# A change to a kernel

A Trainium2 kernel in Tile for eight cores. Each change is traced through the code before it is run; then its result is given, and at the end why.

## The inputs

From the reference program:

~~~python
kernel_name = 'mk_seq_postln_d1_jaxref_r4_1a40e1'
~~~

The reference program's inputs, by name, type and shape, before any split over the cores:

~~~text
L0_attn_x: bfloat16 [1, 4096, 256]
L0_attn_wq: bfloat16 [64, 256]
L0_attn_wk: bfloat16 [64, 256]
L0_attn_wv: bfloat16 [64, 256]
L0_attn_wo: bfloat16 [256, 64]
L0_ffn_w1_w: bfloat16 [1024, 256]
L0_ffn_w1_s: bfloat16 [1024]
L0_ffn_w2_w: bfloat16 [1024, 256]
L0_ffn_w2_s: bfloat16 [1024]
L0_ffn_h1_w: bfloat16 [1024, 1024]
L0_ffn_h1_s: bfloat16 [1024]
L0_ffn_h2_w: bfloat16 [1024, 1024]
L0_ffn_h2_s: bfloat16 [1024]
L0_ffn_w3_w: bfloat16 [256, 1024]
L0_ffn_w3_s: bfloat16 [256]
~~~

## The kernel

This version passes the check below.

~~~python
import math
from contextlib import ExitStack
import concourse.bass as bass
from concourse import mybir
from concourse.libnrt import PhysicalAddress, get_dma_mask_from_physical, logical_to_physical_core_id
BF = mybir.dt.bfloat16
F32 = mybir.dt.float32
ACT = mybir.ActivationFunctionType
ALU = mybir.AluOpType
ENG = mybir.EngineType
ALL8 = ("core_a", "core_b", "hbm")
GROUPS = [list(range(8))]
EPS = 1e-5
EPS_COLUMNS = (0.0184326171875, 0.047119140625)
PIECES = [(0, 2), (2, 1), (3, 1)]
PARTS = [(0, [1, 2, 3, 4, 5, 6, 7]), (1, [1, 2, 3, 4, 5, 6, 7]), (2, [1, 2]), (2, [3, 4, 5, 6]), (2, [7])]
def input_shard_spec():
    return {
        "L0_attn_x": (None, ALL8, None),
        "L0_ffn_w1_w": (ALL8, None),
        "L0_ffn_w2_w": (ALL8, None),
        "L0_ffn_h1_w": (ALL8, None),
        "L0_ffn_h2_w": (ALL8, None),
        "L0_ffn_w3_w": (None, ALL8),
    }
def kernel(tc, ins, outs):
    nc = tc.nc
    with ExitStack() as ctx:
        _body(ctx, tc, nc, ins, outs[0])
def _body(ctx, tc, nc, ins, out):
    sb = ctx.enter_context(tc.sbuf_pool(name="sb", bufs=1))
    hp = ctx.enter_context(tc.sbuf_pool(name="hp", bufs=3))
    ps = ctx.enter_context(tc.psum_pool(name="ps", bufs=1))
    banks = ps.tile([128, 8, 512], F32, name="banks")
    def bank(i, dt=F32):
        return banks[:, i, :] if dt == F32 else banks[:, i, :].bitcast(dt)
    def tile(name, shape, dt=BF):
        return sb.tile(shape, dt, name=name, tag=name)
    x_sb = tile("x_sb", [128, 4, 256])
    wkv = tile("wkv", [128, 256])
    wq = tile("wq", [64, 256])
    wo = tile("wo", [128, 2, 64])
    w12 = tile("w12", [128, 2, 256])
    h1n = tile("h1n", [128, 1024])
    h2n = tile("h2n", [128, 1024])
    w3n = tile("w3n", [128, 2, 128])
    sc_in = tile("sc_in", [34, 128])
    w3sc = tile("w3sc", [128, 2])
    nc.sync.dma_start(out=x_sb[:], in_=ins["L0_attn_x"][0, :, :].rearrange("(p t) e -> p t e", t=4))
    nc.sync.dma_start(out=wkv[0:64, :], in_=ins["L0_attn_wk"][:, :])
    nc.sync.dma_start(out=wkv[64:128, :], in_=ins["L0_attn_wv"][:, :])
    nc.sync.dma_start(out=wo[:], in_=ins["L0_attn_wo"].rearrange("(c p) d -> p c d", p=128))
    nc.sync.dma_start(out=wq[:], in_=ins["L0_attn_wq"][:, :])
    nc.sync.dma_start(out=w12[:, 0], in_=ins["L0_ffn_w1_w"][:, :])
    nc.sync.dma_start(out=w12[:, 1], in_=ins["L0_ffn_w2_w"][:, :])
    nc.sync.dma_start(out=h1n[:], in_=ins["L0_ffn_h1_w"][:, :])
    nc.sync.dma_start(out=h2n[:], in_=ins["L0_ffn_h2_w"][:, :])
    nc.sync.dma_start(out=w3n[:], in_=ins["L0_ffn_w3_w"].rearrange("(c p) k -> p c k", p=128))
    nc.sync.dma_start(out=w3sc[:], in_=ins["L0_ffn_w3_s"].rearrange("(c p) -> p c", p=128))
    for i, k in enumerate(["w1_s", "w2_s", "h1_s", "h2_s"]):
        nc.sync.dma_start(out=sc_in[i * 8 : i * 8 + 8, :], in_=ins["L0_ffn_" + k].rearrange("(m p) -> m p", p=128))
    e_all = tile("e_all", [128, 256])
    w12_all = tile("w12_all", [128, 8, 512])
    h1_all = tile("h1_all", [128, 8, 1024])
    h2_all = tile("h2_all", [128, 8, 1024])
    w3_all = tile("w3_all", [128, 8, 256])
    fins = [tile(f"fin{i}", [128, len(ranks), PIECES[p][1] * 256]) for i, (p, ranks) in enumerate(PARTS)]
    shared = [e_all[:], w12_all[:], h1_all[:], h2_all[:], w3_all[:]] + [f[:] for f in fins]
    ctx.enter_context(tc.manual_schedule(engines={ENG.PE, ENG.DVE, ENG.Activation, ENG.Pool}))
    zero = tile("zero", [128, 512])
    nc.vector.memset(zero[:], 0.0)
    eps = tile("eps", [128, 1], F32)
    nc.vector.memset(eps[:], EPS)
    mhalf = tile("mhalf", [128, 1], F32)
    nc.vector.memset(mhalf[:], -0.5)
    warm = tile("warm", [128, 1], F32)
    nc.scalar.activation(warm[:], eps[:], ACT.Sqrt)
    ident = tile("ident", [128, 128])
    nc.gpsimd.memset(ident[:], 0.0)
    nc.gpsimd.affine_select(out=ident[:], in_=ident[:], pattern=[[-1, 128]], compare_op=ALU.not_equal,
                            fill=1.0, base=0, channel_multiplier=1)
    nc.gpsimd.memset(sc_in[32:34, :], 0.0)
    cen = tile("cen", [128, 2, 256])
    nc.gpsimd.memset(cen[:], -1.0 / 256)
    for c in range(2):
        nc.gpsimd.affine_select(out=cen[:, c], in_=cen[:, c], pattern=[[-1, 256]], compare_op=ALU.not_equal,
                                fill=255.0 / 256, base=128 * c, channel_multiplier=1)
    wo_rep = tile("wo_rep", [128, 2, 4, 8, 16])
    for c in range(2):
        nc.gpsimd.tensor_copy(wo_rep[:, c], wo[:, c, :].rearrange("p (h o d) -> p h o d", h=4, o=1).to_broadcast([128, 4, 8, 16]))
    pid = nc.sync.partition_id()
    cc = ctx.enter_context(tc.collective(replica_groups=GROUPS, shared_outs=shared, sems=5 + len(PARTS)))
    def gather(sem, every, mine, repeat="R p f -> S p R f"):
        inc = cc.remote_dma_broadcast_einops(every[:], mine, remote_sem=sem, repeat=repeat)
        cc.wait_inc(sem, inc, acquire=[every[:]])
    def dummy(n, i):
        p = bank(i)
        for _ in range(n):
            nc.tensor.matmul(p, lhsT=zero[:, 0:128], rhs=zero[:], start=True, stop=True)
    dummy(5, 7)
    xT = tile("xT", [128, 2, 512])
    wkvT = tile("wkvT", [128, 2, 128])
    wqT = tile("wqT", [128, 2, 64])
    def x_transpose(t):
        p = bank(t, BF)
        for c in range(2):
            nc.tensor.transpose(p[:, c * 128 : (c + 1) * 128], x_sb[:, t, c * 128 : (c + 1) * 128], ident[:])
        copy = nc.vector.tensor_copy if t % 2 == 0 else nc.scalar.copy
        copy(xT[:, :, t * 128 : (t + 1) * 128], p[:, 0:256].rearrange("p (c r) -> p c r", c=2))
    x_transpose(0)
    x_transpose(1)
    p = bank(4, BF)
    for c in range(2):
        nc.tensor.transpose(p[:, c * 128 : (c + 1) * 128], wkv[:, c * 128 : (c + 1) * 128], ident[:])
    nc.vector.tensor_copy(wkvT[:], p[:, 0:256].rearrange("p (c k) -> p c k", c=2))
    x_transpose(2)
    x_transpose(3)
    kv = tile("kv", [128, 4, 128])
    def kv_rows(t, p):
        for c in range(2):
            nc.tensor.matmul(p, lhsT=xT[:, c, t * 128 : (t + 1) * 128], rhs=wkvT[:, c, :], start=(c == 0), stop=(c == 1))
    p = bank(6)
    kv_rows(0, p[:, 0:128])
    kv_rows(1, p[:, 128:256])
    nc.vector.tensor_copy(kv[:, 0:2], p[:, 0:256].rearrange("p (t k) -> p t k", t=2))
    p = bank(7)
    kv_rows(2, p[:, 0:128])
    nc.scalar.copy(kv[:, 2], p[:, 0:128])
    p = bank(4)
    kv_rows(3, p[:, 0:128])
    nc.scalar.copy(kv[:, 3], p[:, 0:128])
    p = bank(5, BF)
    for c in range(2):
        nc.tensor.transpose(p[:, c * 64 : (c + 1) * 64], wq[:, c * 128 : (c + 1) * 128], ident[0:64, 0:64])
    nc.scalar.copy(wqT[:], p[:, 0:128].rearrange("p (c k) -> p c k", c=2))
    for t in range(4):
        for hi in range(4):
            nc.tensor.matmul(banks[0:16, hi, 0:64], lhsT=kv[:, t, 64 + hi * 16 : 80 + hi * 16], rhs=kv[:, t, 0:64],
                             start=(t == 0), stop=(t == 3))
    e_sb = tile("e_sb", [16, 4, 64])
    nc.vector.tensor_copy(e_sb[:, 0:2], banks[0:16, 0:2, 0:64])
    nc.scalar.copy(e_sb[:, 2:4], banks[0:16, 2:4, 0:64])
    gather(cc.sems[0], e_all, e_sb[:].rearrange("p h a -> p (h a)"), "R p f -> S (R p) f")
    p12 = bank(7, BF)
    for w in range(2):
        for c in range(2):
            j = w * 2 + c
            nc.tensor.transpose(p12[:, j * 128 : (j + 1) * 128], w12[:, w, c * 128 : (c + 1) * 128], ident[:])
    w12_mine = tile("w12_mine", [128, 512])
    nc.scalar.copy(w12_mine[:], p12[:, 0:512])
    gather(cc.sems[1], w12_all, w12_mine[:])
    w3s = tile("w3s", [128, 2, 128])
    nc.gpsimd.tensor_tensor(w3s[:], w3n[:], w3sc[:].rearrange("p (c o) -> p c o", o=1).to_broadcast([128, 2, 128]), ALU.mult)
    woR = tile("woR", [128, 4, 256])
    for half in range(2):
        p = bank((4, 6)[half])
        for j in range(2):
            for c in range(2):
                nc.tensor.matmul(p[:, j * 256 : (j + 1) * 256], lhsT=wo_rep[:, c, half * 2 + j].rearrange("p r d -> p (r d)"),
                                 rhs=cen[:, c, :], start=(c == 0), stop=(c == 1))
        dst, src = woR[:, half * 2 : half * 2 + 2], p.rearrange("p (h e) -> p h e", h=2)
        if half == 0:
            nc.vector.tensor_scalar(dst, src, math.sqrt(3.0 / 64), None, ALU.mult)
        else:
            nc.scalar.mul(dst, src, math.sqrt(3.0 / 64))
    p = bank(5)
    for c in range(2):
        nc.tensor.matmul(p[0:64, :], lhsT=wqT[:, c, :], rhs=xT[:, c, :], start=(c == 0), stop=(c == 1))
    qT = tile("qT", [64, 512])
    nc.vector.tensor_copy(qT[:], p[0:64, :])
    y_ps = [bank(i) for i in (4, 7, 0, 1)]
    def y_from_x(t):
        for c in range(2):
            nc.tensor.matmul(y_ps[t][:, 0:256], lhsT=xT[:, c, t * 128 : (t + 1) * 128], rhs=cen[:, c, :],
                             start=(c == 0), stop=False)
    y_from_x(0)
    b_ps = [bank(2), bank(3)]
    b_sb = tile("b_sb", [64, 256])
    for i in range(2):
        for hi in range(4):
            nc.tensor.matmul(b_ps[i][0:64, 0:128], lhsT=e_all[:, hi * 64 : (hi + 1) * 64],
                             rhs=woR[:, hi, i * 128 : (i + 1) * 128], start=(hi == 0), stop=(hi == 3))
    nc.vector.tensor_copy(b_sb[:, 0:128], b_ps[0][0:64, 0:128])
    nc.scalar.copy(b_sb[:, 128:256], b_ps[1][0:64, 0:128])
    def y_from_attention(t, o, n):
        nc.tensor.matmul(y_ps[t][:, o : o + n], lhsT=qT[:, t * 128 : (t + 1) * 128], rhs=b_sb[:, o : o + n],
                         start=False, stop=(o + n == 256))
    y_from_x(1)
    for o in (0, 128):
        for t in (0, 1):
            y_from_attention(t, o, 128)
    h1_ps = bank(6, BF)
    for k in range(8):
        nc.tensor.transpose(h1_ps[:, k * 128 : (k + 1) * 128], h1n[:, k * 128 : (k + 1) * 128], ident[:])
    for t in (2, 3):
        y_from_x(t)
    for t in (2, 3):
        y_from_attention(t, 0, 256)
    s_ps = bank(3, BF)[:, 512:546]
    nc.tensor.transpose(s_ps, sc_in[:], ident[0:34, 0:34])
    h2_ps = bank(5, BF)
    def h2_transposes(ks):
        for k in ks:
            nc.tensor.transpose(h2_ps[:, k * 128 : (k + 1) * 128], h2n[:, k * 128 : (k + 1) * 128], ident[:])
    h2_transposes(range(2))
    x1T = tile("x1T", [128, 2, 512])
    y_sb = tile("y_sb", [128, 2, 256])
    diag = tile("diag", [128, 2, 128])
    x1 = tile("x1", [128, 4, 256])
    mv = tile("mv", [128, 4, 2], F32)
    sd = tile("sd", [128, 4], F32)
    rs = tile("rs", [128, 4], F32)
    scale = tile("scale", [128, 32], F32)
    def squares(t):
        junk = hp.tile([128, 256], BF, name="junk")
        nc.scalar.activation(junk[:], y_ps[t][:, 0:256], ACT.Square, scale=1.0 / 16, accum_out=mv[:, t, 1:2])
    def statistics(t):
        st = hp.tile([128, 6], F32, name="st")
        nc.vector.bn_stats(st[:], y_ps[t][:, 0:256])
        return st
    def moments(t, st):
        nc.vector.bn_aggr(mv[:, t, :], st[:])
    def scaled(t, engine):
        if engine is nc.vector:
            nc.vector.tensor_scalar(x1[:, t], y_ps[t][:, 0:256], rs[:, t : t + 1], None, ALU.mult)
        else:
            nc.scalar.mul(x1[:, t], y_ps[t][:, 0:256], rs[:, t : t + 1])
    def transposes(pair):
        if pair == 0:
            for t in range(2):
                for c in (1, 0):
                    nc.tensor.matmul(banks[:, 2 + t, c * 128 : (c + 1) * 128], lhsT=y_sb[:, t, c * 128 : (c + 1) * 128],
                                     rhs=diag[:, t], start=True, stop=True)
        else:
            for c in (1, 0):
                for t in range(2):
                    nc.tensor.transpose(bank(c, BF)[:, t * 128 : (t + 1) * 128], x1[:, 2 + t, c * 128 : (c + 1) * 128], ident[:])
    def x1T_copies(pair, copies):
        for c in (1, 0):
            if pair == 0:
                for t in range(2):
                    copies[t](x1T[:, c, t * 128 : (t + 1) * 128], banks[:, 2 + t, c * 128 : (c + 1) * 128])
            else:
                copies[c](x1T[:, c, 256:512], bank(c, BF)[:, 0:256])
    h = tile("h", [128, 8, 512])
    up_banks = [4, 7, 2, 3, 6, 4, 7, 0, 1, 2, 3, 6, 4, 7, 0, 1]
    def up_matmuls(half, m):
        p = bank(up_banks[half * 8 + m]).rearrange("p (w r) -> p w r", w=2)
        for w, c in ((0, 1), (1, 1), (0, 0), (1, 0)):
            nc.tensor.matmul(p[:, w], lhsT=w12_all[:, m, (w * 2 + c) * 128 : (w * 2 + c + 1) * 128],
                             rhs=x1T[:, c, half * 256 : half * 256 + 256], start=(w == 0 and c == 1), stop=(w == 1 and c == 0))
        return p
    def up_gate(half, m, p):
        s = hp.tile([128, 256], BF, name="silu")
        nc.scalar.activation(s[:], p[:, 0], ACT.Silu, scale=scale[:, m : m + 1])
        nc.vector.scalar_tensor_tensor(h[:, m, half * 256 : half * 256 + 256], p[:, 1], scale[:, 8 + m : 9 + m], s[:],
                                       ALU.mult, ALU.mult)
    h1_mine = tile("h1_mine", [128, 1024])
    x1e = tile("x1e", [128, 2, 129])
    nc.gpsimd.memset(x1e[:, 0, 128:129], EPS_COLUMNS[0])
    nc.gpsimd.memset(x1e[:, 1, 128:129], EPS_COLUMNS[1])
    squares(0)
    squares(1)
    for t in range(2):
        nc.vector.tensor_copy(y_sb[:, t], y_ps[t][:, 0:256])
    nc.scalar.activation(sd[:, 0:2], mv[:, 0:2, 1], ACT.Sqrt, bias=eps[:])
    nc.vector.reciprocal(rs[:, 0:2], sd[:, 0:2])
    nc.vector.tensor_scalar(diag[:, 0], ident[:], rs[:, 0:1], None, ALU.mult)
    nc.scalar.mul(diag[:, 1], ident[:], rs[:, 1:2])
    st = statistics(2)
    transposes(0)
    w3_ps = bank(0)[:, 256:512]
    for c in range(2):
        nc.tensor.matmul(w3_ps, lhsT=w3s[:, c, :], rhs=cen[:, c, :], start=(c == 0), stop=(c == 1))
    h2_transposes(range(2, 8))
    x1T_copies(0, (nc.vector.tensor_copy, nc.scalar.copy))
    moments(2, st)
    nc.scalar.activation(warm[:], eps[:], ACT.Silu)
    w3_mine = tile("w3_mine", [128, 256])
    st = statistics(3)
    nc.vector.tensor_copy(w3_mine[:], w3_ps)
    moments(3, st)
    nc.vector.tensor_scalar(sd[:, 2:4], mv[:, 2:4, 1], EPS, None, ALU.add)
    nc.vector.tensor_copy(scale[:], s_ps[:, 0:32])
    nc.vector.tensor_copy(h1_mine[:], h1_ps)
    nc.gpsimd.tensor_tensor(rs[:, 2:4], sd[:, 2:4], mhalf[:].to_broadcast([128, 2]), ALU.pow)
    gather(cc.sems[2], h1_all, h1_mine[:])
    gather(cc.sems[4], w3_all, w3_mine[:])
    scaled(3, nc.vector)
    up = [up_matmuls(0, m) for m in range(5)]
    up_gate(0, 0, up[0])
    scaled(2, nc.scalar)
    nc.gpsimd.tensor_copy(x1e[:, :, 0:128], x1[:, 3].rearrange("p (c e) -> p c e", c=2))
    transposes(1)
    up_gate(0, 1, up[1])
    x1T_copies(1, (nc.vector.tensor_copy, nc.scalar.copy))
    up_gate(0, 2, up[2])
    up_gate(0, 3, up[3])
    up_gate(0, 4, up[4])
    for t in range(2):
        nc.gpsimd.tensor_scalar(x1[:, t], y_sb[:, t], rs[:, t : t + 1], None, ALU.mult)
    for m in range(5, 8):
        up_gate(0, m, up_matmuls(0, m))
    h2_mine = tile("h2_mine", [128, 1024])
    for m in range(8):
        up_gate(1, m, up_matmuls(1, m))
        if m in (1, 4):
            o = (m // 4) * 512
            nc.vector.tensor_copy(h2_mine[:, o : o + 512], h2_ps[:, o : o + 512])
    gather(cc.sems[3], h2_all, h2_mine[:])
    g1 = tile("g1", [128, 8, 512])
    def mid(m):
        p = bank((2, 3, 6, 4)[m % 4])
        for k in range(8):
            nc.tensor.matmul(p, lhsT=h1_all[:, m, k * 128 : (k + 1) * 128], rhs=h[:, k], start=(k == 0), stop=(k == 7))
        nc.scalar.activation(g1[:, m], p, ACT.Gelu, scale=scale[:, 16 + m : 17 + m])
    for m in range(8):
        mid(m)
    g2 = tile("g2", [128, 8, 512])
    o_sb = tile("o_sb", [128, 4, 256])
    fout = out[0].rearrange("(r p t) e -> p r t e", r=8, p=128)
    def low(piece, m):
        t0, n = PIECES[piece]
        rows = slice(t0 * 128, (t0 + n) * 128)
        p = bank(m % 4)
        for k in range(8):
            nc.tensor.matmul(p[:, 0 : n * 128], lhsT=h2_all[:, m, k * 128 : (k + 1) * 128], rhs=g1[:, k, rows],
                             start=(k == 0), stop=(k == 7))
        nc.scalar.activation(g2[:, m, rows], p[:, 0 : n * 128], ACT.Gelu, scale=scale[:, 24 + m : 25 + m])
    def down(t, last):
        cols = slice(t * 128, (t + 1) * 128)
        y, n = (banks[:, 4:6, 0:129], 128) if last else (banks[:, 6 + t % 2 : 7 + t % 2, 0:256], 256)
        parts = [(y[:, i, 0:n], i * n) for i in range(256 // n)]
        if last:
            for i in range(2):
                nc.tensor.matmul(y[:, i], lhsT=ident[:], rhs=x1e[:, i], start=True, stop=False)
        for k in range(8):
            for p, o in parts:
                nc.tensor.matmul(p, lhsT=g2[:, k, cols], rhs=w3_all[:, k, o : o + n], start=(k == 0 and not last), stop=(k == 7))
        var = hp.tile([128, 2], F32, name="var")
        rstd = hp.tile([128, 1], F32, name="rstd")
        if last:
            junk = hp.tile([128, 2, 129], BF, name="junk2")
            nc.scalar.activation(junk[:], y, ACT.Square, scale=1.0 / 16, accum_out=var[:, 1:2])
        else:
            full = hp.tile([128, 256], F32, name="full")
            nc.vector.tensor_tensor(full[:], parts[0][0], x1[:, t], ALU.add)
            parts = [(full[:], 0)]
            st = hp.tile([128, 6], F32, name="st")
            nc.vector.bn_stats(st[:], full[:])
            nc.vector.bn_aggr(var[:], st[:])
            nc.vector.tensor_scalar(var[:, 1:2], var[:, 1:2], EPS, None, ALU.add)
        nc.gpsimd.tensor_tensor(rstd[:], var[:, 1:2], mhalf[:], ALU.pow)
        for i, (p, o) in enumerate(parts):
            dst = o_sb[:, t, o : o + n]
            if i == 0:
                nc.vector.tensor_scalar(dst, p, rstd[:], None, ALU.mult)
            else:
                nc.scalar.mul(dst, p, rstd[:])
    def send(piece):
        t0, n = PIECES[piece]
        mine = o_sb[:, t0 : t0 + n].rearrange("p t e -> p (t e)")
        nc.sync.dma_start(out=fout[:, 0, t0 : t0 + n, :], in_=o_sb[:, t0 : t0 + n, :], cond=(pid == 0))
        groups = [i for i, (p, _) in enumerate(PARTS) if p == piece]
        for arm in tc.SwitchCoreId([ENG.Pool], n=512):
            rank = arm.logical % 8
            for i in groups:
                ranks = PARTS[i][1]
                if rank == 0:
                    cc.wait_inc(cc.sems[5 + i], sum(_route(arm, r)[1] for r in ranks), acquire=[fins[i][:]])
                elif rank in ranks:
                    to, _, mask = _route(arm, rank)
                    cc.remote_dma(fins[i][:, rank - ranks[0], :], mine, remote_sem=cc.sems[5 + i], pid=to.pnc,
                                  routing_id=to.rid, dma_engine_mask=mask)
        for i in groups:
            ranks = PARTS[i][1]
            nc.sync.dma_start(out=fout[:, ranks[0] : ranks[-1] + 1, t0 : t0 + n, :],
                              in_=fins[i][:].rearrange("p r (t e) -> p r t e", e=256), cond=(pid == 0))
    last = len(PIECES) - 1
    for piece in range(last + 1):
        for m in range(8):
            low(piece, m)
            if m == 0 and piece:
                t0, n = PIECES[piece - 1]
                for t in range(t0, t0 + n):
                    down(t, False)
                send(piece - 1)
    t0, n = PIECES[last]
    for t in range(t0, t0 + n):
        down(t, True)
    send(last)
def _route(arm, rank):
    first = arm.logical - arm.logical % 8
    here = logical_to_physical_core_id(first + rank, arm.node_id_4, trn_type="TRN2")
    there = logical_to_physical_core_id(first, arm.node_id_4, trn_type="TRN2")
    mask = get_dma_mask_from_physical(here, there)
    return PhysicalAddress.from_phys(there, node_id=arm.node_id_4), bin(mask).count("1"), mask
~~~

## The check

Each version is built for the chip and then run in the instruction-level simulator with its race detector on. The run must end, and the outputs must be finite and agree with the reference within bounds. A version can fail by a data race, a semaphore race, a deadlock, NaN or inf, wrong values, a read of memory that it has not written, or a refusal by the build. The simulator fills memory that was never written with NaN and refuses most reads of bytes that still belong to an earlier tile. Tile gives a tile its slot at its first write; tiles of one tag take their slots in the order in which the code first writes them, while other ready work may be reordered; a deadlock over slots is found when the kernel is built. The race detector takes semaphore waits and drains, with what follows from them, as order. Queue order serves between TensorE's matmuls and transposes, except in the row-tile case below; on another engine it does not order a compute instruction's write after an earlier compute instruction's read, whatever the distance. It also counts as data races, when nothing orders them, two engines on one PSUM bank and 32-partition quadrant, reads included; two matmuls from different row tiles of one tiling mode into one bank and quadrant; and two Pool instructions in which different Q7 cores both read or both write the same 16 partitions, the cores being counted from each operand's start partition. A wait on an engine's compute instruction covers its earlier compute instructions. Most reads of SBUF or PSUM bytes last written under another tensor's name are refused, padding included.

## Change 1, to the kernel above

~~~diff
--- before.py
+++ after.py
@@ -46,9 +46,11 @@
     w3n = tile("w3n", [128, 2, 128])
     sc_in = tile("sc_in", [34, 128])
     w3sc = tile("w3sc", [128, 2])
-    nc.sync.dma_start(out=x_sb[:], in_=ins["L0_attn_x"][0, :, :].rearrange("(p t) e -> p t e", t=4))
-    nc.sync.dma_start(out=wkv[0:64, :], in_=ins["L0_attn_wk"][:, :])
-    nc.sync.dma_start(out=wkv[64:128, :], in_=ins["L0_attn_wv"][:, :])
+    x_in = ins["L0_attn_x"][0, :, :].rearrange("(p t) e -> p t e", t=4)
+    nc.sync.dma_start(out=x_sb[:, 0:2], in_=x_in[:, 0:2])
+    nc.scalar.dma_start(out=wkv[0:64, :], in_=ins["L0_attn_wk"][:, :])
+    nc.sync.dma_start(out=x_sb[:, 2:4], in_=x_in[:, 2:4])
+    nc.scalar.dma_start(out=wkv[64:128, :], in_=ins["L0_attn_wv"][:, :])
     nc.sync.dma_start(out=wo[:], in_=ins["L0_attn_wo"].rearrange("(c p) d -> p c d", p=128))
     nc.sync.dma_start(out=wq[:], in_=ins["L0_attn_wq"][:, :])
     nc.sync.dma_start(out=w12[:, 0], in_=ins["L0_ffn_w1_w"][:, :])
@@ -91,8 +93,8 @@
     pid = nc.sync.partition_id()
     cc = ctx.enter_context(tc.collective(replica_groups=GROUPS, shared_outs=shared, sems=5 + len(PARTS)))
     def gather(sem, every, mine, repeat="R p f -> S p R f"):
-        inc = cc.remote_dma_broadcast_einops(every[:], mine, remote_sem=sem, repeat=repeat)
-        cc.wait_inc(sem, inc, acquire=[every[:]])
+        inc = cc.remote_dma_broadcast_einops(every, mine, remote_sem=sem, repeat=repeat)
+        cc.wait_inc(sem, inc, acquire=[every])
     def dummy(n, i):
         p = bank(i)
         for _ in range(n):
@@ -119,28 +121,21 @@
     def kv_rows(t, p):
         for c in range(2):
             nc.tensor.matmul(p, lhsT=xT[:, c, t * 128 : (t + 1) * 128], rhs=wkvT[:, c, :], start=(c == 0), stop=(c == 1))
-    p = bank(6)
-    kv_rows(0, p[:, 0:128])
-    kv_rows(1, p[:, 128:256])
-    nc.vector.tensor_copy(kv[:, 0:2], p[:, 0:256].rearrange("p (t k) -> p t k", t=2))
-    p = bank(7)
-    kv_rows(2, p[:, 0:128])
-    nc.scalar.copy(kv[:, 2], p[:, 0:128])
-    p = bank(4)
-    kv_rows(3, p[:, 0:128])
-    nc.scalar.copy(kv[:, 3], p[:, 0:128])
+    for t in range(4):
+        p = bank((6, 7, 0, 1)[t])[:, 0:128]
+        kv_rows(t, p)
+        copy = nc.vector.tensor_copy if t % 2 == 0 else nc.scalar.copy
+        copy(kv[:, t], p)
     p = bank(5, BF)
     for c in range(2):
         nc.tensor.transpose(p[:, c * 64 : (c + 1) * 64], wq[:, c * 128 : (c + 1) * 128], ident[0:64, 0:64])
     nc.scalar.copy(wqT[:], p[:, 0:128].rearrange("p (c k) -> p c k", c=2))
+    e_ps = banks[0:64, 2, 0:64]
     for t in range(4):
-        for hi in range(4):
-            nc.tensor.matmul(banks[0:16, hi, 0:64], lhsT=kv[:, t, 64 + hi * 16 : 80 + hi * 16], rhs=kv[:, t, 0:64],
-                             start=(t == 0), stop=(t == 3))
-    e_sb = tile("e_sb", [16, 4, 64])
-    nc.vector.tensor_copy(e_sb[:, 0:2], banks[0:16, 0:2, 0:64])
-    nc.scalar.copy(e_sb[:, 2:4], banks[0:16, 2:4, 0:64])
-    gather(cc.sems[0], e_all, e_sb[:].rearrange("p h a -> p (h a)"), "R p f -> S (R p) f")
+        nc.tensor.matmul(e_ps, lhsT=kv[:, t, 64:128], rhs=kv[:, t, 0:64], start=(t == 0), stop=(t == 3))
+    e_sb = tile("e_sb", [64, 64])
+    nc.vector.tensor_copy(e_sb[:], e_ps)
+    gather(cc.sems[0], e_all[:].rearrange("q (h a) -> q h a", h=4), e_sb[:].rearrange("(h p) a -> p h a", p=16), "R p h a -> S (R p) h a")
     p12 = bank(7, BF)
     for w in range(2):
         for c in range(2):
@@ -148,7 +143,7 @@
             nc.tensor.transpose(p12[:, j * 128 : (j + 1) * 128], w12[:, w, c * 128 : (c + 1) * 128], ident[:])
     w12_mine = tile("w12_mine", [128, 512])
     nc.scalar.copy(w12_mine[:], p12[:, 0:512])
-    gather(cc.sems[1], w12_all, w12_mine[:])
+    gather(cc.sems[1], w12_all[:], w12_mine[:])
     w3s = tile("w3s", [128, 2, 128])
     nc.gpsimd.tensor_tensor(w3s[:], w3n[:], w3sc[:].rearrange("p (c o) -> p c o", o=1).to_broadcast([128, 2, 128]), ALU.mult)
     woR = tile("woR", [128, 4, 256])
@@ -284,8 +279,8 @@
     nc.vector.tensor_copy(scale[:], s_ps[:, 0:32])
     nc.vector.tensor_copy(h1_mine[:], h1_ps)
     nc.gpsimd.tensor_tensor(rs[:, 2:4], sd[:, 2:4], mhalf[:].to_broadcast([128, 2]), ALU.pow)
-    gather(cc.sems[2], h1_all, h1_mine[:])
-    gather(cc.sems[4], w3_all, w3_mine[:])
+    gather(cc.sems[2], h1_all[:], h1_mine[:])
+    gather(cc.sems[4], w3_all[:], w3_mine[:])
     scaled(3, nc.vector)
     up = [up_matmuls(0, m) for m in range(5)]
     up_gate(0, 0, up[0])
@@ -307,7 +302,7 @@
         if m in (1, 4):
             o = (m // 4) * 512
             nc.vector.tensor_copy(h2_mine[:, o : o + 512], h2_ps[:, o : o + 512])
-    gather(cc.sems[3], h2_all, h2_mine[:])
+    gather(cc.sems[3], h2_all[:], h2_mine[:])
     g1 = tile("g1", [128, 8, 512])
     def mid(m):
         p = bank((2, 3, 6, 4)[m % 4])
~~~

### Trace

1. Hunks in order.
 - Loads: `x_sb` arrives in two DMAs (`[:, 0:2]`, `[:, 2:4]`) on the sync queue. The two `wkv` halves move to the scalar queue.
 - `gather`: `every` is now an access pattern, passed to the broadcast and to `acquire`.
 - K/V: tiles t = 0..3 use banks 6, 7, 0, 1, each with its own copy (DVE, ACT, DVE, ACT). Before, the banks were 6, 6, 7, 4.
 - E: four 16-row groups in banks 0-3 become one 64-row group in bank 2. `e_sb` goes from [16, 4, 64] to [64, 64]. The gather source becomes `"(h p) a -> p h a"` and the destination a `q h a` view.
 - The other four gathers only gain `[:]`.

2. Loads. `x_in` is [128, 4, 256], and its slices 0:2 and 2:4 cover t = 0..3 exactly once. `x_sb[:, 0:2]` has shape [128, 2, 256], which matches. `x_transpose(0)` and `(1)` read the first half, `(2)` and `(3)` the second. `wkv` rows 0-63 and 64-127 are both written before the first transpose of `wkv` in program order. Could the DMAs finish out of order across queues? The Trainium skill's DMA page says that issuing queues give no mutual order and that only the full semaphore count shows landed data. Each transpose reads tracked bytes of tiles written by those DMAs, so Tile waits on each writer. The destinations are disjoint, so no write-write order is needed. Both queues are HWDGE, with no cast and no transpose, hence legal.

3. K/V banks.
 - t = 0: bank 6 has no earlier user.
 - t = 1: bank 7 was written by `dummy(5, 7)`, also PE, so queue order holds. ACT then copies it.
 - t = 2: bank 0 held `x_transpose(0)` output, read by the DVE copy to `xT`. The matmul follows a tracked read.
 - t = 3: bank 1 held `x_transpose(1)`, read by ACT, and the same tracking applies.
 Each group opens with `start=(c == 0)` and closes at c = 1 in its own bank, so no group clears another's bits. `p` is [128, 128], and `kv[:, t]` is [128, 128]. All four slots of `kv` are written. Closed.

4. Could a later user of these banks be caught by the new placement? `p12 = bank(7, BF)` follows the ACT copy of `kv[:, 1]`, a same-bank read by another engine that is tracked. `y_ps[2]` is bank 0 and `y_ps[3]` is bank 1; their `y_from_x` calls come after the copies of `kv[:, 2]` and `kv[:, 3]`. Bank 4 now holds only `wkvT` data before `woR`, and the DVE copy to `wkvT` has read it. No stale group is open in any of them.

5. E matmul. Old head hi: `lhsT=kv[:, t, 64 + hi*16 : 80 + hi*16]` gave 16 rows in bank hi. New: `lhsT=kv[:, t, 64:128]` gives row 16*hi + p, with the same 64 columns. For hi = 2, p = 3 the row is 35, from column 64 + 35 = 99 of kv; the old slice starts at 96, and its fourth column is 99. Equal. t = 0 starts, t = 1 and 2 add, t = 3 stops. Bank 2 held `x_transpose(2)` output, already copied by DVE under tracking. The DVE copy then fills all of `e_sb[0:64, 0:64]`. The next user of bank 2 is `b_ps[0]`, after that copy. Arithmetic and banks are sound.

6. Gather destination. `e_all[:].rearrange("q (h a) -> q h a", h=4)` is [128, 4, 64], steps inside the row of 64 elements and 1. The row index (R p) is R*16 + p, up to 127, in dim 0. Columns h*64 + a match the later `e_all[:, hi * 64 : (hi + 1) * 64]`. The acquired view covers all of `e_all`. The destination is an ordinary SBUF pattern.

7. Gather source: `e_sb[:].rearrange("(h p) a -> p h a", p=16)`. The tile row is 64 bf16 elements, 128 bytes. In flat indexing the pattern is [[64, 16], [16*64 = 1024, 4], [1, 64]]. Dim 0 steps one partition with count 16. Dim 1 steps 16 rows, that is sixteen whole partitions, with count 4. Is that addressable by a DMA on SBUF? The Trainium skill's DMA rules name this form: an SBUF-side pattern whose non-leading dim steps whole partitions builds and runs, but the DGE takes the partition from dim 0 only and applies later steps inside that partition's row. The exemption there is for a destination walked through a DGE shape register; this is a source.

8. Addresses under that rule, partition p = 0..15:
 - h = 0: bytes 0-127 of `e_sb` in partition p, correct.
 - h = 1: byte offset 1024 * 2 = 2048, 1920 bytes past the end of the 128-byte row.
 - h = 2: offset 4096.
 - h = 3: offset 6144.
 `e_sb` occupies only 128 bytes per partition, so three of four blocks lie outside it, in whatever follows in the `sb` pool. The tiles first written next are `w12_mine` (1024 bytes), `w3s` (512) and `woR` (2048). If they follow directly, offset 2048 falls in `woR`, which the code writes after this gather. Such bytes are either unwritten or carry another tensor's name. The rows meant for h = 1..3, in partitions 16-63, are never read.

9. Does the einops helper split the pattern into one transfer per h, which would make each legal? The body of `remote_dma_broadcast_einops` is not printed. The old source `e_sb[:].rearrange("p h a -> p (h a)")` kept partitions in dim 0 alone, so it did not rest on any such split. The string `"R p h a -> S (R p) h a"` keeps h as a plain axis and asks for no split.

10. Remaining gathers. `w12_all[:]`, `h1_all[:]`, `w3_all[:]` and `h2_all[:]` are the same views formerly built inside `gather`. Semaphores 0-4 keep one gather each, and the increments come from the call's return, so no wait count changes. The scalar-queue DMAs precede `manual_schedule`, and their wait-side readers are transposes on PE.

11. Weighing. Loads, banks, accumulation groups and semaphores close. The one fault is the source of the first gather: a partition step in a later dim, which by the DMA rule runs along the row past `e_sb`. It is the same on every schedule and met at the first exchange. The forecast is an access outside the tile, to unwritten or foreign bytes. A refusal by the builder of the same pattern, or wrong values in `e_all`, are the nearer alternatives. A pass would need the unprinted helper to split the pattern by h, or the addressing to be flat.

Verdict before the run: it reads memory that it has not written, or goes out of bounds (chance of passing: 36 in 100).

### Result

The version was refused by the build.

~~~text
AssertionError: an SBUF operand that walks partition rows in a dim other than its first is built with AP.rearrange_multi_partition, not passed as a plain AP: AP(tensor=Tile(name='e_sb_215', shape=VecI64([128, 64]), dtype=dt.bfloat16, base_partition=0, manual_sbuf_range=None, manual_base_name=None, donated_from=None), offset=0, ap=[[64, 16], [1024, 4], [1, 64]], const_val=None, runtime_checks=(), dep_tracking_offset=None)
~~~

## Trying a fix

Step 7 found this fault: the message's [1024, 4] after [64, 16] is the walk over sixteen rows of `e_sb` in dim 1. Each head must instead be sent from its own 16-row slice, with partitions in dim 0, and one wait must count all four pushes.

~~~diff
--- before.py
+++ after.py
@@ -136,5 +136,7 @@
     e_sb = tile("e_sb", [64, 64])
     nc.vector.tensor_copy(e_sb[:], e_ps)
-    gather(cc.sems[0], e_all[:].rearrange("q (h a) -> q h a", h=4), e_sb[:].rearrange("(h p) a -> p h a", p=16), "R p h a -> S (R p) h a")
+    e_inc = sum(cc.remote_dma_broadcast_einops(e_all[:, hi * 64 : (hi + 1) * 64], e_sb[hi * 16 : (hi + 1) * 16, :],
+                                               remote_sem=cc.sems[0], repeat="R p f -> S (R p) f") for hi in range(4))
+    cc.wait_inc(cc.sems[0], e_inc, acquire=[e_all[:]])
     p12 = bank(7, BF)
     for w in range(2):
~~~

Each source is a plain [16, 64] slice and each destination a 64-column slice of `e_all`, so no later dim steps partitions. The four pushes write disjoint columns. Their counts, 16 each, are summed to 64 before the single wait, so none arrives uncounted. The new risks are that the unprinted helper refuses a column slice of a shared tile or four sends on one semaphore, or that the refusal hid a fault in the loads or banks. Chance of passing: 73 in 100.

The patched version passed the check.

The pass confirms that four plain slices, counted by one wait, cure the refused source for the check; it was not run on a chip. The 64-row matmul and single copy stay, but the single exchange becomes four pushes. "Each head must instead be sent from its own 16-row slice" says too much: the message allows a view built with `AP.rearrange_multi_partition`. The 16 per push is not in the printed lines.

## Why change 1 failed

The build itself states the deciding rule: a plain AP on SBUF may walk partition rows in its first dim alone. The Trainium skill's DMA page gives the addressing rule likely behind it, that the partition comes from dim 0 only. Before the change the heads lay in the free dimension of `e_sb` [16, 4, 64], so merging them left the partitions in dim 0.

On a chip. The build refuses this version, so no program exists and nothing reaches a chip.

The trace in hindsight. Step 7 found the right operand and pattern; step 8 worked out addresses that no build reached. The error is in step 11, which ranked an access outside the tile first and left "A refusal by the builder of the same pattern" as an alternative. Step 7 had repeated the DMA page's phrase "builds and runs", and step 11 took it as describing this builder, without asking whether a build-time check meets the pattern before any address is formed. The check's own list includes "a refusal by the build", and the step of 1024 against a 64-element row is fixed at build time. The page says that such a pattern builds; the message shows this builder asserting on it.

Step 9 rightly left the helper's body open. The patched version needs no split inside the helper, since each of its four sources is already a slice of 16 rows.

To carry over. When a change moves an axis from the free dimension into the partitions and then rearranges the SBUF operand of a remote transfer, write out its [step, count] pairs: a later dim stepping a whole number of rows is refused at build as a plain AP. Send one slice of rows per block and count all the sends in the wait, or build the view with the constructor that the message names.
